# A change to a kernel

A Trainium2 kernel in Tile for eight cores. Each change is traced through the code before it is run; then its result is given, and at the end why.

## The inputs

From the reference program:

~~~python
kernel_name = 'mk_conv_attn_hybrid_d2_conv_nhwc256_r2_eed214'
~~~

The reference program's inputs, by name, type and shape, before any split over the cores:

~~~text
x: bfloat16 [4, 48, 48, 128]
L0_conv_sin: bfloat16 [48, 48, 16]
L0_conv_cos: bfloat16 [48, 48, 16]
L0_conv_mask: bfloat16 [8, 2304, 2304]
L0_conv_Wq: bfloat16 [128, 128]
L0_conv_bq: bfloat16 [128]
L0_conv_Wk: bfloat16 [128, 128]
L0_conv_bk: bfloat16 [128]
L0_conv_Wv: bfloat16 [128, 128]
L0_conv_bv: bfloat16 [128]
L0_conv_dw_w: bfloat16 [5, 5, 1, 128]
L0_conv_dw_b: bfloat16 [128]
L0_conv_Wo: bfloat16 [128, 128]
L0_conv_bo: bfloat16 [128]
L1_attn_Wq: bfloat16 [128, 128]
L1_attn_bq: bfloat16 [128]
L1_attn_Wk: bfloat16 [128, 128]
L1_attn_bk: bfloat16 [128]
L1_attn_Wv: bfloat16 [128, 128]
L1_attn_bv: bfloat16 [128]
L1_ffn_Wr: bfloat16 [128, 8]
L1_ffn_br: bfloat16 [8]
L1_ffn_W1: bfloat16 [8, 128, 256]
L1_ffn_b1: bfloat16 [8, 256]
L1_ffn_W2: bfloat16 [8, 256, 128]
L1_ffn_b2: bfloat16 [8, 128]
L1_ffn_gamma: bfloat16 [128]
L1_ffn_beta: bfloat16 [128]
~~~

## The kernel

This version passes the check below. Parts that the changes do not touch are left out, as marked.

~~~python
import concourse.bass as bass
import concourse.tile as tile
from concourse import mybir
from concourse.masks import make_identity
DT = mybir.dt
BF = DT.bfloat16
F32 = DT.float32
AF = mybir.ActivationFunctionType
ALU = mybir.AluOpType
AX = mybir.AxisListType
GROUPS = [list(range(8))]
NT = 2304
# ... lines 13 to 19 stand in the diff
        "L0_conv_mask": (ax, None, None),
        "L0_conv_Wq": (None, ax),
# ... lines 22 to 35 stand in the diff
    const = tc.sbuf_pool(name="const", bufs=1)
# ... lines 37 to 111 stand in the diff
                tp = ps.tile([128, 6, 128], BF, name="tp", tag="tp")
                for i in range(6):
                    nc.tensor.transpose(tp[:, i, :], xt[b][:, g * 6 + i, :], ident[:])
                nc.scalar.copy(xT[b][:, :, g * 6:(g + 1) * 6], tp[:].rearrange("c i p -> c p i"))
                for s in range(2):
                    nc.vector.bn_stats(st[:, g * 2 + s, :], tp[:, s * 3:(s + 1) * 3, :].rearrange("c i p -> c (i p)"))
            nc.vector.bn_aggr(mv[:, b, :], st[:].rearrange("p a b -> p (a b)"))
        gm = pp.tile([128, 128], F32, name="gm")
        nc.gpsimd.memset(gm[:], 0.25)
        gmv = gm[:].rearrange("p (g f) -> p g f", f=4)
        nc.gpsimd.affine_select(out=gmv, in_=gmv, compare_op=ALU.is_ge, fill=0.0, base=0,
                                pattern=[[-4, 32], [0, 4]], channel_multiplier=1)
# ... lines 124 to 129 left out
        gps = ps.tile([128, 8], F32, name="gps", tag="small")
        nc.tensor.matmul(gps[:], lhsT=gm[:], rhs=me[:].rearrange("p a b -> p (a b)"), start=True, stop=True)
        ga = pp.tile([128, 2, 4], F32, name="ga")
        nc.vector.tensor_copy(ga[:].rearrange("p a b -> p (a b)"), gps[:])
        vr = pp.tile([128, 4], F32, name="vr")
        nc.vector.tensor_mul(vr[:], ga[:, 0, :], ga[:, 0, :])
        nc.vector.tensor_sub(vr[:], ga[:, 1, :], vr[:])
        rs = pp.tile([128, 4], F32, name="rs")
        nc.scalar.activation(rs[:], vr[:], AF.Ln, bias=eps5[:])
        nc.scalar.activation(rs[:], rs[:], AF.Exp, scale=-0.5)
        nmr = pp.tile([128, 4], F32, name="nmr")
        nc.vector.tensor_mul(nmr[:], ga[:, 0, :], rs[:])
        nc.vector.tensor_scalar_mul(nmr[:], nmr[:], -1.0)
# ... lines 143 to 347 stand in the diff
    tn = ct([128, 18, 128], BF, "tn")
    tnT = ct([128, NT], BF, "tnT")
    VB = ct([128, 18, 130], BF, "VB")
    QP = ct([128, 1152], BF, "QP")
    T2o = ct([128, 9, 128], F32, "T2o")
    def small_ln(pool, src, ntile, out_fn, eps, name):
        mvv = pool.tile([128, ntile, 2], F32, name=name + "mv")
        for i in range(ntile):
            stt = pool.tile([128, 6], F32, name=name + "st", tag=name + "st", bufs=4)
            nc.vector.bn_stats(stt[:], src[:, i, :])
            nc.vector.bn_aggr(mvv[:, i, :], stt[:])
        r = pool.tile([128, ntile], F32, name=name + "r")
        nc.scalar.activation(r[:], mvv[:, :, 1], AF.Ln, bias=eps[:])
        nc.scalar.activation(r[:], r[:], AF.Exp, scale=-0.5)
        nm = pool.tile([128, ntile], F32, name=name + "nm")
        nc.vector.tensor_mul(nm[:], mvv[:, :, 0], r[:])
        nc.vector.tensor_scalar_mul(nm[:], nm[:], -1.0)
        for i in range(ntile):
            out_fn(i, nm[:, i:i + 1], r[:, i:i + 1])
    with tc.sbuf_pool(name="p2", bufs=1) as pp, tc.psum_pool(name="p2ps", bufs=2) as ps:
        wqk = pp.tile([128, 3, 128], BF, name="wqk")
        nc.gpsimd.dma_start(out=wqk[:, 0, :], in_=ins["L1_attn_Wq"][:, :])
        nc.gpsimd.dma_start(out=wqk[:, 1, :], in_=ins["L1_attn_Wk"][:, :])
        nc.gpsimd.dma_start(out=wqk[:, 2, :], in_=ins["L1_attn_Wv"][:, :])
        brw = pp.tile([1, 2, 128], BF, name="brw")
        nc.gpsimd.dma_start(out=brw[:, 0, :], in_=ins["L1_attn_bq"][:].unsqueeze(0))
        nc.gpsimd.dma_start(out=brw[:, 1, :], in_=ins["L1_attn_bv"][:].unsqueeze(0))
        wT = pp.tile([128, 2, 128], BF, name="wT")
        tp = ps.tile([128, 2, 128], BF, name="tpw", tag="tp")
        for k in range(2):
            nc.tensor.transpose(tp[:, k, :], wqk[:, k, :], ident[:])
        nc.vector.tensor_copy(wT[:], tp[:])
        gp = ps.tile([128, 128], F32, name="gp", tag="mm")
        nc.tensor.matmul(gp[:], lhsT=wT[:, 0, :], rhs=wT[:, 1, :], start=True, stop=True)
        G = pp.tile([128, 128], BF, name="G")
        nc.vector.tensor_copy(G[:], gp[:])
        bq = pp.tile([128, 1], BF, name="bq")
        bp = ps.tile([128, 1], F32, name="bp", tag="mm")
        nc.tensor.matmul(bp[:], lhsT=brw[:, 0, :], rhs=ones[0:1, 0:1], start=True, stop=True)
        nc.vector.tensor_copy(bq[:], bp[:])
        bp2 = ps.tile([128, 1], F32, name="bp2", tag="mm")
# ... lines 389 to 391 left out
        bvp = ps.tile([128, 128], F32, name="bvp", tag="mm")
        nc.tensor.matmul(bvp[:], lhsT=ones[0:1, :], rhs=brw[:, 1, :], start=True, stop=True)
        bvb = pp.tile([128, 128], F32, name="bvb")
        nc.vector.tensor_copy(bvb[:], bvp[:])
        RL = pp.tile([8, NT], F32, name="RL")
        RB = pp.tile([8, NT], BF, name="RB")
        AT = pp.tile([128, NT], BF, name="AT")
        for g in range(6):
            sl = slice(g * 384, (g + 1) * 384)
            nc.scalar.activation(RL[:, sl], LT[:, sl], AF.Ln)
            nc.scalar.activation(RB[:, sl], RL[:, sl], AF.Exp, scale=-1.0)
            bc = ps.tile([128, 384], F32, name="bc", tag="mm")
            nc.tensor.matmul(bc[:], lhsT=E8[:].rearrange("p a b -> p (a b)"), rhs=RB[:, sl], start=True, stop=True)
            nc.vector.tensor_tensor(AT[:, sl], OT[:, sl], bc[:], ALU.mult)
            tt = ps.tile([128, 3, 128], F32, name="tt", tag="tt")
            for i in range(3):
                k = g * 3 + i
                nc.tensor.matmul(tt[:, i, :], lhsT=AT[:, k * 128:(k + 1) * 128], rhs=wo[:], start=True, stop=True)
            nc.vector.tensor_add(T[:, g * 3:(g + 1) * 3, :], tt[:], XR[:, g * 3:(g + 1) * 3, :])
        def ln1(i, nm, r):
            if i % 2 == 0:
                nc.scalar.activation(tn[:, i, :], T[:, i, :], AF.Identity, bias=nm, scale=r)
            else:
                nc.vector.tensor_scalar(tn[:, i, :], T[:, i, :], r, nm, ALU.mult, ALU.add)
        small_ln(pp, T, 18, ln1, eps5, "l1")
        for g in range(3):
            tp = ps.tile([128, 6, 128], BF, name="tp2", tag="tp")
# ... lines 419 to 427 stand in the diff
            vp = ps.tile([128, 3, 128], F32, name="vp", tag="tt")
            for i in range(3):
# ... lines 430 to 436 stand in the diff
            m = pp.tile([128, 3, 3], F32, name="m")
            for j in range(3):
                q = QP[:, (g * 3 + j) * 128:(g * 3 + j + 1) * 128]
                for c in range(2):
                    a = s1p.tile([128, 1024], F32, name="a")
                    for e in range(2):
                        c0 = c * 1024 + e * 512
                        nc.tensor.matmul(a[:, e * 512:(e + 1) * 512], lhsT=q, rhs=tnT[:, c0:c0 + 512], start=True, stop=True)
                    nc.vector.reduce_max(m[:, j, c:c + 1], a[:], axis=AX.X)
            a = s1p.tile([128, 4, 256], F32, name="a")
            for j in range(3):
                q = QP[:, (g * 3 + j) * 128:(g * 3 + j + 1) * 128]
                nc.tensor.matmul(a[:, j, :], lhsT=q, rhs=tnT[:, 2048:2304], start=True, stop=True)
            nc.vector.reduce_max(m[:, :, 2], a[:, 0:3, :], axis=AX.X)
            m2 = pp.tile([128, 3], F32, name="m2")
            nc.vector.reduce_max(m2[:], m[:], axis=AX.X)
            D = pp.tile([128, 3, 128], BF, name="D")
            for j in range(3):
                nc.vector.tensor_scalar(D[:, j, :], ident[:], m2[:, j:j + 1], -1.0, ALU.mult, ALU.mult)
            P = pp.tile([128, 18, 384], BF, name="P")
            pv = pvp.tile([128, 3, 130], F32, name="pv")
            for i in range(18):
                st = stp.tile([128, 384], F32, name="st")
                nc.tensor.matmul(st[:], lhsT=tnT[:, i * 128:(i + 1) * 128], rhs=QP[:, g * 384:(g + 1) * 384], start=True, stop=False)
                nc.tensor.matmul(st[:], lhsT=ones[:], rhs=D[:].rearrange("p a b -> p (a b)"), start=False, stop=True)
                nc.scalar.activation(P[:, i, :], st[:], AF.Exp)
                for j in range(3):
                    nc.tensor.matmul(pv[:, j, 0:129], lhsT=P[:, i, j * 128:(j + 1) * 128], rhs=VB[:, i, 0:129],
                                     start=(i == 0 and j == 0), stop=i == 17, skip_group_check=True)
            rl = pp.tile([128, 3, 1], F32, name="rl")
            nc.vector.reciprocal(rl[:], pv[:, :, 128:129])
            for j in range(3):
                nc.vector.scalar_tensor_tensor(T2o[:, g * 3 + j, :], pv[:, j, 0:128], rl[:, j, :], T2o[:, g * 3 + j, :], ALU.mult, ALU.add)
    u = ct([128, 9, 128], F32, "u")
    ub = ct([128, 9, 128], BF, "ub")
    uT = ct([128, 1152], BF, "uT")
    with tc.sbuf_pool(name="p4", bufs=1) as pp, tc.psum_pool(name="p4ps", bufs=2) as ps:
        W1 = pp.tile([128, 8, 256], BF, name="W1")
        nc.gpsimd.dma_start(out=W1[:], in_=ins["L1_ffn_W1"][:, :, :].rearrange("e d f -> d e f"))
        W2 = pp.tile([128, 8, 2, 128], BF, name="W2")
        nc.gpsimd.dma_start(out=W2[:], in_=ins["L1_ffn_W2"][:, :, :].rearrange("e (k p) d -> p e k d", p=128))
        b1r = pp.tile([16, 128], BF, name="b1r")
        nc.gpsimd.dma_start(out=b1r[:], in_=ins["L1_ffn_b1"][:, :].rearrange("e (k p) -> (e k) p", p=128))
        b2r = pp.tile([1, 8, 128], BF, name="b2r")
        nc.gpsimd.dma_start(out=b2r[:], in_=ins["L1_ffn_b2"][:, :].unsqueeze(0))
        gbr = pp.tile([1, 2, 128], BF, name="gbr")
        nc.gpsimd.dma_start(out=gbr[:, 0, :], in_=ins["L1_ffn_gamma"][:].unsqueeze(0))
        nc.gpsimd.dma_start(out=gbr[:, 1, :], in_=ins["L1_ffn_beta"][:].unsqueeze(0))
        wrb = pp.tile([128, 8], BF, name="wrb")
        nc.gpsimd.dma_start(out=wrb[:], in_=ins["L1_ffn_Wr"][:, :])
# ... lines 487 to 489 left out
        nc.gpsimd.dma_start(out=brb[:], in_=ins["L1_ffn_br"][:].unsqueeze(0))
        br = pp.tile([1, 8], F32, name="br")
        nc.gpsimd.tensor_copy(br[:], brb[:])
        b1p = ps.tile([128, 16], BF, name="b1p", tag="tp")
        nc.tensor.transpose(b1p[:], b1r[:], ident[0:16, 0:16])
        b1 = pp.tile([128, 8, 2], F32, name="b1")
        nc.vector.tensor_copy(b1[:].rearrange("p a b -> p (a b)"), b1p[:])
        gbp = ps.tile([128, 2, 128], F32, name="gbp", tag="mm")
        for k in range(2):
            nc.tensor.matmul(gbp[:, k, :], lhsT=ones[0:1, :], rhs=gbr[:, k, :], start=True, stop=True)
        gb = pp.tile([128, 2, 128], F32, name="gb")
        nc.vector.tensor_copy(gb[:], gbp[:])
        def ln2(i, nm, r):
            if i % 2 == 0:
                nc.scalar.activation(u[:, i, :], T2o[:, i, :], AF.Identity, bias=nm, scale=r)
            else:
                nc.vector.tensor_scalar(u[:, i, :], T2o[:, i, :], r, nm, ALU.mult, ALU.add)
        small_ln(pp, T2o, 9, ln2, eps5, "l2")
        nc.vector.tensor_copy(ub[:], u[:])
        sp = ps.tile([128, 1], F32, name="sp", tag="mm")
# ... lines 510 to 514 left out
        with tc.collective(replica_groups=GROUPS, shared_outs=[sall[:]], sems=1) as cc:
            (recv,) = cc.sems
            n = cc.remote_dma_broadcast_einops(sall[:], ssum[:], remote_sem=recv, repeat="R p c -> S p R c")
            cc.wait_inc(recv, n, acquire=[sall[:]])
        for g in range(3):
            tp = ps.tile([128, 3, 128], BF, name="tp3", tag="tp")
# ... lines 521 to 531 left out
        nc.tensor.matmul(lp[:], lhsT=onesf[0:1, 0:5], rhs=br[:], start=False, stop=True)
        def softmax(src, np_, w, name, scale=None):
            mxx = pp.tile([np_, 1], F32, name=name + "m")
            nc.vector.reduce_max(mxx[:], src, axis=AX.X)
# ... lines 536 to 538 left out
            nc.scalar.activation(e[:], src, AF.Exp, bias=mxx[:], accum_out=s[:])
# ... lines 540 to 543 left out
        sel = pp.tile([5, 2], F32, name="sel")
        nc.vector.tensor_copy(sel[:, 0:1], identf[0:5, 4:5])
        nc.vector.tensor_scalar(sel[:, 1:2], identf[0:5, 4:5], -float(NT), float(NT), ALU.mult, ALU.add)
        rp = ps.tile([1, 2, 8], F32, name="rp", tag="mm")
        for k in range(2):
            nc.tensor.matmul(rp[:, k, :], lhsT=sel[:, k:k + 1], rhs=rw[:], start=True, stop=True)
# ... lines 550 to 553 left out
        nc.vector.tensor_scalar(sc[:], sc[:], 1440.0, 1.0, ALU.mult, ALU.min)
# ... lines 555 to 560 left out
        wp = ps.tile([128, 2], F32, name="wp", tag="mm")
        nc.tensor.matmul(wp[:], lhsT=onesf[0:1, :], rhs=tw[:], start=True, stop=True)
# ... lines 563 to 569 left out
        for k in range(2):
            e = nc.vector.value_load(mi8[0:1, k:k + 1], min_val=0, max_val=7)
            nc.vector.tensor_copy(W1s[:, k:k + 1, :], W1[:, bass.ds(e, 1), :])
            nc.vector.tensor_copy(b1s[:, k:k + 1, :], b1[:, bass.ds(e, 1), :])
            nc.vector.tensor_scalar_mul(W2s[:, k:k + 1], W2[:, bass.ds(e, 1)], twb[:, k:k + 1])
            nc.vector.tensor_scalar_mul(b2t[:, k:k + 1, :], b2r[:, bass.ds(e, 1), :], twb[0:1, k:k + 1])
        nc.vector.tensor_add(b2s[:], b2t[:, 0, :], b2t[:, 1, :])
        HT = pp.tile([128, 4, 1152], BF, name="HT")
        for g in range(3):
            for f in range(4):
                hp = ps.tile([128, 384], F32, name="hp", tag="hp")
                nc.tensor.matmul(hp[:], lhsT=W1s[:, f // 2, (f % 2) * 128:(f % 2 + 1) * 128], rhs=uT[:, g * 384:(g + 1) * 384], start=True, stop=True)
                nc.scalar.activation(HT[:, f, g * 384:(g + 1) * 384], hp[:], AF.Gelu, bias=b1s[:, f // 2, f % 2:f % 2 + 1])
        R = pp.tile([128, 9, 128], F32, name="R")
        for g in range(3):
            yp = ps.tile([128, 3, 128], F32, name="yp", tag="mm")
            for i in range(3):
# ... lines 587 to 589 left out
                nc.tensor.matmul(yp[:, i, :], lhsT=ones[0:1, :], rhs=b2s[:], start=False, stop=True)
            nc.vector.tensor_add(R[:, g * 3:(g + 1) * 3, :], yp[:], u[:, g * 3:(g + 1) * 3, :])
        Z = pp.tile([128, 9, 128], F32, name="Z")
        def ln3(i, nm, r):
            nc.vector.tensor_scalar(Z[:, i, :], R[:, i, :], r, nm, ALU.mult, ALU.add)
        small_ln(pp, R, 9, ln3, eps5, "l3")
        mine = pp.tile([128, 9, 128], BF, name="mine")
        nc.vector.tensor_mul(Z[:], Z[:], gb[:, 0:1, :].to_broadcast([128, 9, 128]))
        nc.vector.tensor_add(mine[:], Z[:], T2o[:])
        every = pp.tile([128, 8, 1152], BF, name="every")
        with tc.collective(replica_groups=GROUPS, shared_outs=[every[:]], sems=1) as cc:
            (recv,) = cc.sems
            n = cc.remote_dma_broadcast_einops(every[:], mine[:].rearrange("p a b -> p (a b)"), remote_sem=recv, repeat="R p f -> S p R f")
            cc.wait_inc(recv, n, acquire=[every[:]])
        for r in range(8):
# ... lines 605 to 609 stand in the diff
~~~

## The check

Each version is built for the chip and then run in the instruction-level simulator with its race detector on. The run must end, and the outputs must be finite and agree with the reference within bounds. A version can fail by a data race, a semaphore race, a deadlock, NaN or inf, wrong values, a read of memory that it has not written, or a refusal by the build. The simulator fills memory that was never written with NaN and refuses most reads of bytes that still belong to an earlier tile. Tile gives a tile its slot at its first write; tiles of one tag take their slots in the order in which the code first writes them, while other ready work may be reordered; a deadlock over slots is found when the kernel is built. The race detector takes semaphore waits and drains, with what follows from them, as order. Queue order serves between TensorE's matmuls and transposes, except in the row-tile case below; on another engine it does not order a compute instruction's write after an earlier compute instruction's read, whatever the distance. It also counts as data races, when nothing orders them, two engines on one PSUM bank and 32-partition quadrant, reads included; two matmuls from different row tiles of one tiling mode into one bank and quadrant; and two Pool instructions in which different Q7 cores both read or both write the same 16 partitions, the cores being counted from each operand's start partition. A wait on an engine's compute instruction covers its earlier compute instructions. Most reads of SBUF or PSUM bytes last written under another tensor's name are refused, padding included.

## Change 1, to the kernel above

~~~diff
--- before.py
+++ after.py
@@ -13,7 +13,10 @@
 RT = 63
 NTL = 37
 NPAD = RT * NTL
-NKM = 6
+NKM = 4
+NKP = 3
+NQ = 4
+PIECES = [(0, 2016), (2016, 2304)]
 def input_shard_spec():
     ax = ("core_a", "core_b", "hbm")
     return {
@@ -22,14 +25,16 @@
         "L0_conv_Wk": (None, ax),
         "L0_conv_bq": (ax,),
         "L0_conv_bk": (ax,),
+        "L0_conv_Wv": (None, ax),
+        "L0_conv_bv": (ax,),
+        "L0_conv_dw_w": (None, None, None, ax),
+        "L0_conv_dw_b": (ax,),
     }
 def kernel(tc, ins, outs):
     nc = tc.nc
     pid = nc.partition_id()
     half = pid % 2
     bo = pid // 2
-    oth = nc.s_assert_within(pid + 1 - 2 * half, 0, 7)
-    nhalf = nc.s_assert_within(1 - half, 0, 1)
     x = ins["x"]
     xf = x[:, :, :, :].rearrange("b h w c -> (b h w) c")
     outf = outs[0][:, :, :, :].rearrange("b h w c -> (b h w) c")
@@ -37,75 +42,104 @@
     cp = const.__enter__()
     dram = tc.tile_pool(name="dram", bufs=1, space=bass.MemoryType.DRAM)
     dp = dram.__enter__()
-    def ct(shape, dtype, name):
+    def cct(shape, dtype, name):
         return cp.tile(shape, dtype, name=name)
-    ident = ct([128, 128], BF, "ident")
+    ident = cct([128, 128], BF, "ident")
     make_identity(nc, ident[:])
-    identf = ct([128, 128], F32, "identf")
+    identf = cct([128, 128], F32, "identf")
     nc.gpsimd.tensor_copy(identf[:], ident[:])
-    ones = ct([128, 128], BF, "ones")
+    ones = cct([128, 128], BF, "ones")
     nc.gpsimd.memset(ones[:], 1.0)
-    onesf = ct([128, 128], F32, "onesf")
+    onesf = cct([128, 128], F32, "onesf")
     nc.gpsimd.memset(onesf[:], 1.0)
-    eps5 = ct([128, 1], F32, "eps5")
+    eps5 = cct([128, 1], F32, "eps5")
     nc.gpsimd.memset(eps5[:], 1e-5)
-    KM = [ct([128, NT], BF, f"km{j}") for j in range(NKM)]
-    VA = ct([128, 18, 4, 32], BF, "va")
-    QX = ct([128, NPAD], BF, "qx")
-    dmask = ct([128, 4, RT], BF, "dmask")
-    Osb = ct([128, NPAD], BF, "osb")
-    XR = ct([128, 18, 128], F32, "xr")
-    sendO = dp.tile([8, 16, NT], BF, name="sendO")
-    sendL = dp.tile([8, NT], BF, name="sendL")
+    KM = [cct([128, NT], BF, f"km{j}") for j in range(NKM)]
+    KP = [cct([128, 2, NT], BF, f"kp{j}") for j in range(NKP)]
+    Q1 = [cct([128, 2, 2, 32], BF, f"q1{j}") for j in range(NQ)]
+    Q2 = [cct([128, 2, 4, 32], BF, f"q2{j}") for j in range(NQ)]
+    VA = cct([128, 18, 4, 32], BF, "va")
+    C = cct([128, NPAD + 1], BF, "c")
+    QX1 = cct([128, 2, NPAD + 1], BF, "qx1")
+    bm = cct([128, 4], F32, "bm")
+    Osb = cct([128, NPAD], BF, "osb")
+    LPo = cct([128, NT], BF, "LPo")
+    OT = cct([128, NT], BF, "OT")
+    LT = cct([8, NT], BF, "LT")
+    sendP = dp.tile([8, 16, NT], BF, name="sendP")
+    sendO = [dp.tile([8, 16, n1 - n0], BF, name=f"sendO{j}") for j, (n0, n1) in enumerate(PIECES)]
+    sendL = [dp.tile([8, n1 - n0], BF, name=f"sendL{j}") for j, (n0, n1) in enumerate(PIECES)]
     mask = ins["L0_conv_mask"]
-    def load_mask(t):
+    def load_km(t):
         n0 = t * RT
         r = min(RT, NT - n0)
         nc.sync.dma_start(out=KM[t % NKM][65:65 + r, :], in_=mask[0, n0:n0 + r, :])
-    with tc.sbuf_pool(name="pro", bufs=1) as pp, tc.sbuf_pool(name="pro2", bufs=2) as pp2, \
-            tc.psum_pool(name="props", bufs=2) as ps:
-        xt = [pp.tile([128, 18, 128], BF, name=f"xt{b}") for b in range(4)]
+    def load_kp(t):
+        n0 = t * RT
+        for s in range(2):
+            m0 = n0 + 32 * s
+            r = min(32, NT - m0)
+            for p in range(2):
+                nc.sync.dma_start(out=KP[t % NKP][64 * s + 32:64 * s + 32 + r, p, :], in_=mask[0, m0:m0 + r, :])
+    pro = tc.sbuf_pool(name="pro", bufs=1)
+    pp = pro.__enter__()
+    with tc.sbuf_pool(name="pro2", bufs=2) as pp2, tc.psum_pool(name="props", bufs=2) as ps:
+        xt = [pp2.tile([128, 18, 128], BF, name=f"xt{b}", bufs=1) for b in range(4)]
         qs = [nc.sync, nc.scalar, nc.sync, nc.scalar]
         for b in range(4):
             qs[b].dma_start(out=xt[b][:], in_=xf[b * NT:(b + 1) * NT, :].rearrange("(p i) c -> p i c", i=18))
+        sc2 = pp2.tile([128, 2, 18, 16], BF, name="sc2", bufs=1)
+        for k, nm in enumerate(("L0_conv_cos", "L0_conv_sin")):
+            nc.gpsimd.dma_start(out=sc2[:, k], in_=ins[nm][:, :, :].rearrange("h w d -> (h w) d").rearrange("(p i) d -> p i d", i=18))
         wsm = pp.tile([128, 2, 16], BF, name="wsm")
-        nc.gpsimd.dma_start(out=wsm[:, 0, :], in_=ins["L0_conv_Wq"][:, :])
-        nc.gpsimd.dma_start(out=wsm[:, 1, :], in_=ins["L0_conv_Wk"][:, :])
+        nc.scalar.dma_start(out=wsm[:, 0, :], in_=ins["L0_conv_Wq"][:, :])
+        nc.scalar.dma_start(out=wsm[:, 1, :], in_=ins["L0_conv_Wk"][:, :])
+        brow = pp.tile([1, 4, 16], BF, name="brow")
+        for k, nm in enumerate(("L0_conv_bq", "L0_conv_bk", "L0_conv_bv", "L0_conv_dw_b")):
+            nc.scalar.dma_start(out=brow[:, k, :], in_=ins[nm][:].unsqueeze(0))
         wvh = pp.tile([128, 16], BF, name="wvh")
-        nc.gpsimd.dma_start(out=wvh[:], in_=ins["L0_conv_Wv"][:, bass.ds(pid * 16, 16)])
-        sc2 = pp.tile([128, 18, 2, 16], BF, name="sc2")
-        nc.gpsimd.dma_start(out=sc2[:, :, 0, :], in_=ins["L0_conv_cos"][:, :, :].rearrange("h w d -> (h w) d").rearrange("(p i) d -> p i d", i=18))
-        nc.gpsimd.dma_start(out=sc2[:, :, 1, :], in_=ins["L0_conv_sin"][:, :, :].rearrange("h w d -> (h w) d").rearrange("(p i) d -> p i d", i=18))
-        brow = pp.tile([1, 2, 16], BF, name="brow")
-        nc.gpsimd.dma_start(out=brow[:, 0, :], in_=ins["L0_conv_bq"][:].unsqueeze(0))
-        nc.gpsimd.dma_start(out=brow[:, 1, :], in_=ins["L0_conv_bk"][:].unsqueeze(0))
-        WA = pp.tile([128, 4, 16], BF, name="WA")
-        BR = pp.tile([1, 2, 4, 16], BF, name="BR")
+        nc.scalar.dma_start(out=wvh[:], in_=ins["L0_conv_Wv"][:, :])
+        dww = pp.tile([25, 16], BF, name="dww")
+        nc.scalar.dma_start(out=dww[:], in_=ins["L0_conv_dw_w"][:, :, :, :].rearrange("a b o c -> (a b o) c"))
+        WB = pp.tile([128, 2, 4, 2, 4, 16], BF, name="WB")
+        nc.gpsimd.memset(WB[:], 0.0)
+        WVP = pp.tile([128, 4, 2, 4, 16], BF, name="WVP")
+        nc.gpsimd.memset(WVP[:], 0.0)
+        wr4 = pp.tile([128, 2, 2, 16], BF, name="wr4")
+        BR = pp.tile([1, 4, 8, 16], BF, name="BR")
+        br4 = pp.tile([1, 2, 2, 16], BF, name="br4")
         def rot4(dst, src, eng):
-            eng.tensor_copy(dst[:, 0, :], src[:, 0, :])
-            eng.tensor_scalar_mul(dst[:, 2, :], src[:, 1, :], 0.25)
-            for a, s, f in ((1, 0, 1.0), (3, 1, 0.25)):
-                d2 = dst[:, a, :].rearrange("p (i two) -> p i two", two=2)
+            for s, f in ((0, 1.0), (1, 0.25)):
+                eng.tensor_scalar_mul(dst[:, 0, s, :], src[:, s, :], f)
+                d2 = dst[:, 1, s, :].rearrange("p (i two) -> p i two", two=2)
                 s2 = src[:, s, :].rearrange("p (i two) -> p i two", two=2)
                 eng.tensor_scalar_mul(d2[:, :, 0], s2[:, :, 1], -f)
                 eng.tensor_scalar_mul(d2[:, :, 1], s2[:, :, 0], f)
-        rot4(WA, wsm, nc.gpsimd)
-        rot4(BR[:, 0], brow, nc.gpsimd)
-        nc.gpsimd.tensor_copy(BR[:, 1], BR[:, 0])
-        bps = ps.tile([128, 1], F32, name="bps", tag="small")
-        nc.tensor.matmul(bps[:], lhsT=BR[:].rearrange("p a b c -> p (a b c)"), rhs=ones[0:1, 0:1], start=True, stop=True)
-        bcol = pp.tile([128, 1], F32, name="bcol")
-        nc.vector.tensor_copy(bcol[:], bps[:])
-        sc8 = pp.tile([128, 18, 4, 32], BF, name="sc8")
-        nc.gpsimd.tensor_copy(sc8[:], sc2[:].rearrange("p i a d -> p i (a d)").unsqueeze(2).to_broadcast([128, 18, 4, 32]))
-        CS = pp.tile([128, 128, 18], BF, name="CS")
-        for g in range(3):
-            tp = ps.tile([128, 6, 128], BF, name="tp", tag="tp")
-            for i in range(6):
-                nc.tensor.transpose(tp[:, i, :], sc8[:, g * 6 + i].rearrange("p a d -> p (a d)"), ident[:])
-            nc.vector.tensor_copy(CS[:, :, g * 6:(g + 1) * 6], tp[:].rearrange("c i p -> c p i"))
+        rot4(wr4, wsm, nc.vector)
+        rot4(br4, brow, nc.vector)
+        for b in range(4):
+            nc.vector.tensor_copy(WB[:, :, b, :, b, :], wr4[:])
+        for r in range(2):
+            nc.vector.tensor_copy(BR[:, r].rearrange("p (s b) d -> p s b d", s=2), br4[:, r].unsqueeze(2).to_broadcast([1, 2, 4, 16]))
+        nc.vector.tensor_copy(BR[:, 2], brow[:, 2:3, :].to_broadcast([1, 8, 16]))
+        nc.vector.tensor_copy(BR[:, 3], brow[:, 3:4, :].to_broadcast([1, 8, 16]))
+        bps = ps.tile([128, 4], F32, name="bps", tag="small")
+        for k in range(4):
+            nc.tensor.matmul(bps[:, k:k + 1], lhsT=BR[:, k].rearrange("p a b -> p (a b)"), rhs=ones[0:1, 0:1], start=True, stop=True)
+        bcol = pp.tile([128, 5], F32, name="bcol")
+        nc.vector.tensor_copy(bcol[:, 0:4], bps[:])
+        nc.vector.tensor_add(bcol[:, 4:5], bcol[:, 2:3], bcol[:, 3:4])
+        CS = [pp2.tile([128, 128, 18], BF, name=f"CS{k}", bufs=1) for k in range(2)]
+        for k in range(2):
+            sc8 = pp2.tile([128, 18, 8, 16], BF, name="sc8")
+            nc.vector.tensor_copy(sc8[:], sc2[:, k].unsqueeze(2).to_broadcast([128, 18, 8, 16]))
+            for g in range(3):
+                tp = ps.tile([128, 6, 128], BF, name="tp", tag="tp")
+                for i in range(6):
+                    nc.tensor.transpose(tp[:, i, :], sc8[:, g * 6 + i].rearrange("p a d -> p (a d)"), ident[:])
+                nc.scalar.copy(CS[k][:, :, g * 6:(g + 1) * 6], tp[:].rearrange("c i p -> c p i"))
         mv = pp.tile([128, 4, 2], F32, name="mv")
-        xT = [pp.tile([128, 128, 18], BF, name=f"xT{b}") for b in range(4)]
+        xT = [pp2.tile([128, 128, 18], BF, name=f"xT{b}", bufs=1) for b in range(4)]
         for b in range(4):
             st = pp2.tile([128, 6, 6], F32, name="st")
             for g in range(3):
@@ -143,205 +177,223 @@
         xn = pp.tile([128, 4, NT], BF, name="xn")
         for b in range(4):
             nc.vector.tensor_scalar(xn[:, b, :], xT[b][:].rearrange("c p i -> c (p i)"), rs[:, b:b + 1], nmr[:, b:b + 1], ALU.mult, ALU.add)
-        selq = [pp.tile([128, 64], BF, name=f"selq{p}") for p in range(2)]
-        selk = [pp.tile([128, 64], BF, name=f"selk{p}") for p in range(2)]
-        for p in range(2):
-            for sel, o in ((selq, 0), (selk, 32)):
-                nc.gpsimd.memset(sel[p][:], 0.0)
-                for b2 in range(2):
-                    b = 2 * p + b2
-                    for e in range(2):
-                        r0 = b2 * 64 + o + 16 * e
-                        nc.gpsimd.tensor_add(sel[p][:, b * 16:(b + 1) * 16], sel[p][:, b * 16:(b + 1) * 16], ident[:, r0:r0 + 16])
-        T2 = [pp.tile([128, NT], BF, name=f"T2{p}") for p in range(2)]
-        CSf = CS[:].rearrange("c p i -> c (p i)")
-        nc.gpsimd.memset(QX[64:128, :], 1.0)
-        nc.gpsimd.memset(QX[0:64, NT:], 0.0)
+        nc.gpsimd.memset(C[:, NT:], 0.0)
+        nc.gpsimd.memset(QX1[:, :, NT:], 0.0)
         chunks = [(c * 512, min(512, NT - c * 512)) for c in range(5)]
         for c0, cw in chunks:
+            ab = []
+            for r in range(2):
+                pj = ps.tile([128, 512], F32, name=f"pj{r}", tag=f"pj{r}", bufs=1)
+                for b in range(4):
+                    nc.tensor.matmul(pj[:, 0:cw], lhsT=WB[:, r, b].rearrange("p a b d -> p (a b d)"), rhs=xn[:, b, c0:c0 + cw],
+                                     start=b == 0, stop=b == 3)
+                t = pp2.tile([128, 512], F32, name=f"ab{r}")
+                nc.vector.scalar_tensor_tensor(t[:, 0:cw], pj[:, 0:cw], bcol[:, r:r + 1], CS[r][:].rearrange("c p i -> c (p i)")[:, c0:c0 + cw], ALU.add, ALU.mult)
+                ab.append(t)
+            nc.vector.tensor_add(C[:, c0:c0 + cw], ab[0][:, 0:cw], ab[1][:, 0:cw])
+        for p in range(2):
+            for s in range(2):
+                nc.scalar.dma_start(out=QX1[64 * s:64 * s + 32, p, 0:NT], in_=C[32 * p:32 * p + 32, 0:NT])
+        for j in range(NKP):
             for p in range(2):
-                pj = ps.tile([128, 512], F32, name="pj", tag="pj")
-                for b2 in range(2):
-                    nc.tensor.matmul(pj[64 * b2:64 * b2 + 64, 0:cw], lhsT=WA[:].rearrange("p a b -> p (a b)"),
-                                     rhs=xn[:, 2 * p + b2, c0:c0 + cw], start=True, stop=True)
-                nc.vector.scalar_tensor_tensor(T2[p][:, c0:c0 + cw], pj[:, 0:cw], bcol[:], CSf[:, c0:c0 + cw], ALU.add, ALU.mult)
-            pq = ps.tile([64, 512], F32, name="pq", tag="tp")
-            for p in range(2):
-                nc.tensor.matmul(pq[:, 0:cw], lhsT=selk[p][:], rhs=T2[p][:, c0:c0 + cw], start=p == 0, stop=p == 1)
-            nc.scalar.copy(KM[0][0:64, c0:c0 + cw], pq[:, 0:cw])
-            pq2 = ps.tile([64, 512], F32, name="pq2", tag="tp")
-            for p in range(2):
-                nc.tensor.matmul(pq2[:, 0:cw], lhsT=selq[p][:], rhs=T2[p][:, c0:c0 + cw], start=p == 0, stop=p == 1)
-            nc.scalar.copy(QX[0:64, c0:c0 + cw], pq2[:, 0:cw])
+                for s in range(2):
+                    nc.sync.dma_start(out=KP[j][64 * s:64 * s + 32, p, :], in_=C[64 + 32 * p:96 + 32 * p, 0:NT])
+            load_kp(j)
+            nc.scalar.dma_start(out=KM[j][0:64, :], in_=C[64:128, 0:NT])
+            load_km(j)
+        for j in range(NKP, NKM):
+            nc.scalar.dma_start(out=KM[j][0:64, :], in_=C[64:128, 0:NT])
+            load_km(j)
         for j in range(NKM):
             nc.gpsimd.memset(KM[j][64:65, :], -1.0)
-        for j in range(1, NKM):
-            nc.sync.dma_start(out=KM[j][0:64, :], in_=KM[0][0:64, :])
-        for t in range(NKM):
-            load_mask(t)
+        nc.vector.reduce_sum(bm[0:64, :], ident[0:64, 0:64].rearrange("p (b d) -> p b d", d=16), axis=AX.X)
+        nc.vector.reduce_sum(bm[64:128, :], ident[64:128, 64:128].rearrange("p (b d) -> p b d", d=16), axis=AX.X)
+        for j in range(NQ):
+            nc.gpsimd.memset(Q1[j][:], 0.0)
+            nc.gpsimd.memset(Q2[j][:], 0.0)
+            for s in range(2):
+                nc.gpsimd.tensor_copy(Q1[j][64 * s + 32:64 * s + 64].rearrange("p a b n -> p (a b) n"),
+                                      ident[64 * s + 32:64 * s + 64, 64 * s + 32:64 * s + 64].unsqueeze(1).to_broadcast([32, 4, 32]))
+            nc.gpsimd.tensor_copy(Q2[j][64:128, 0], ident[64:128, 65:97].unsqueeze(1).to_broadcast([64, 4, 32]))
+            nc.gpsimd.tensor_copy(Q2[j][64:128, 1, :, 0:31], ident[64:128, 97:128].unsqueeze(1).to_broadcast([64, 4, 31]))
         nc.gpsimd.memset(VA[:], 0.0)
         nc.gpsimd.memset(VA[:, :, :, 16:17], 1.0)
         for b in range(4):
-            pv = ps.tile([128, 18, 16], F32, name="pvv", tag="pj")
+            pv = ps.tile([128, 18, 16], F32, name="pvv", tag="tp")
             for i in range(18):
                 nc.tensor.matmul(pv[:, i, :], lhsT=xn[:, b, i * 128:(i + 1) * 128], rhs=wvh[:], start=True, stop=True)
             nc.scalar.copy(VA[:, :, b, 0:16], pv[:])
-        nc.gpsimd.memset(dmask[:], 0.0)
         for b in range(4):
-            nc.gpsimd.tensor_copy(dmask[64:128, b, :], ident[64:128, 65:128])
-            nc.gpsimd.tensor_add(dmask[0:64, b, 0:16], dmask[0:64, b, 0:16], ident[0:64, b * 16:(b + 1) * 16])
-        dsum = pp.tile([64, 4], F32, name="dsum")
-        nc.vector.reduce_sum(dsum[:], dmask[0:64, :, 0:16], axis=AX.X)
-        nc.gpsimd.tensor_copy(dmask[0:64, :, :], dsum[:].unsqueeze(2).to_broadcast([64, 4, RT]))
-        wv = pp.tile([128, 128], BF, name="wv")
-        nc.gpsimd.dma_start(out=wv[:], in_=ins["L0_conv_Wv"][:, :])
-        wo = ct([128, 128], BF, "wo")
-        nc.gpsimd.dma_start(out=wo[:], in_=ins["L0_conv_Wo"][:, :])
-        rows = pp.tile([1, 3, 128], BF, name="rows")
-        nc.gpsimd.dma_start(out=rows[:, 0, :], in_=ins["L0_conv_bv"][:].unsqueeze(0))
-        nc.gpsimd.dma_start(out=rows[:, 1, :], in_=ins["L0_conv_dw_b"][:].unsqueeze(0))
-        nc.gpsimd.dma_start(out=rows[:, 2, :], in_=ins["L0_conv_bo"][:].unsqueeze(0))
-        dww = pp.tile([25, 128], BF, name="dww")
-        nc.gpsimd.dma_start(out=dww[:], in_=ins["L0_conv_dw_w"][:, :, :, :].rearrange("a b o c -> (a b o) c"))
-        cps = ps.tile([128, 2], F32, name="cps", tag="small")
-        for k in range(2):
-            nc.tensor.matmul(cps[:, k:k + 1], lhsT=rows[:, k, :], rhs=ones[0:1, 0:1], start=True, stop=True)
-        bcols = pp.tile([128, 3], F32, name="bcols")
-        nc.vector.tensor_copy(bcols[:, 0:2], cps[:])
-        nc.vector.tensor_add(bcols[:, 2:3], bcols[:, 0:1], bcols[:, 1:2])
+            nc.gpsimd.tensor_copy(WVP[:, b, :, b, :], wvh[:].unsqueeze(1).to_broadcast([128, 2, 16]))
+        dw8 = pp.tile([25, 8, 16], BF, name="dw8")
+        nc.gpsimd.tensor_copy(dw8[:], dww[:].unsqueeze(1).to_broadcast([25, 8, 16]))
         wps = ps.tile([128, 32], BF, name="wps", tag="small")
-        nc.tensor.transpose(wps[:, 0:25], dww[:], ident[0:25, 0:25])
-        dwT = pp.tile([128, 25], F32, name="dwT")
-        nc.vector.tensor_copy(dwT[:], wps[:, 0:25])
-        DG = pp.tile([128, 25, 128], BF, name="DG")
-        for k in range(25):
-            nc.gpsimd.tensor_scalar_mul(DG[:, k, :], ident[:], dwT[:, k:k + 1])
-        xno = pp.tile([128, NT], BF, name="xno")
-        nc.gpsimd.tensor_copy(xno[:].unsqueeze(1), xn[:, bass.ds(bo, 1), :])
-        VP = pp.tile([128, 52, 52], BF, name="VP")
+        nc.tensor.transpose(wps[:, 0:25], dw8[:].rearrange("p a d -> p (a d)"), ident[0:25, 0:25])
+        dwT = pp.tile([128, 6, 5], F32, name="dwT")
+        nc.gpsimd.memset(dwT[:, 5, :], 0.0)
+        nc.vector.tensor_copy(dwT[:, 0:5, :].rearrange("p a b -> p (a b)"), wps[:, 0:25])
+        DG = pp.tile([128, 3, 5, 64], BF, name="DG")
+        for s in range(2):
+            r = slice(64 * s, 64 * s + 64)
+            for j in range(3):
+                nc.gpsimd.tensor_mul(DG[r, j], ident[r, 64 * s:64 * s + 64].unsqueeze(1).to_broadcast([64, 5, 64]),
+                                     dwT[r, 2 * j + s, :].unsqueeze(2).to_broadcast([64, 5, 64]))
+        VP = pp.tile([128, 53, 52], BF, name="VP")
         nc.gpsimd.memset(VP[:], 0.0)
-        LP = pp.tile([128, NT], BF, name="LP")
+        LPs = pp.tile([128, 1152], BF, name="LPs")
+    def lepe_items(stp):
+        out = []
         for c in range(6):
-            pj = ps.tile([128, 8, 48], F32, name="pj2", tag="pj")
-            nc.tensor.matmul(pj[:].rearrange("p a b -> p (a b)"), lhsT=wv[:], rhs=xno[:, c * 384:(c + 1) * 384], start=True, stop=True)
-            nc.scalar.activation(VP[:, 2 + c * 8:10 + c * 8, 2:50], pj[:], AF.Identity, bias=bcols[:, 0:1])
-        for c in range(6):
-            pj = ps.tile([128, 8, 48], F32, name="pj3", tag="pj")
-            for k in range(25):
-                ky, kx = divmod(k, 5)
-                nc.tensor.matmul(pj[:], lhsT=DG[:, k, :], rhs=VP[:, c * 8 + ky:c * 8 + ky + 8, kx:kx + 48], start=k == 0, stop=k == 24)
-            nc.scalar.activation(LP[:, c * 384:(c + 1) * 384], pj[:].rearrange("p a b -> p (a b)"), AF.Identity, bias=bcols[:, 2:3])
-        LPo = pp.tile([128, NT], BF, name="LPo")
-        nc.gpsimd.tensor_copy(LPo[:, 0:1152], LP[:, bass.ds(half * 1152, 1152)])
-        nc.gpsimd.tensor_copy(LPo[:, 1152:], LP[:, bass.ds(nhalf * 1152, 1152)])
+            box = []
+            def vproj(b, c=c, box=box):
+                if b == 0:
+                    box.append(stp.tile([128, 8, 48], F32, name="lv", tag="st"))
+                pj = box[0]
+                nc.tensor.matmul(pj[:].rearrange("p a b -> p (a b)"), lhsT=WVP[:, b].rearrange("p a b d -> p (a b d)"),
+                                 rhs=xn[:, b, c * 384:(c + 1) * 384], start=b == 0, stop=b == 3)
+                if b == 3:
+                    nc.scalar.activation(VP[0:64, 2 + c * 8:10 + c * 8, 2:50], pj[0:64], AF.Identity, bias=bcol[0:64, 2:3])
+                    nc.scalar.activation(VP[64:128, 1 + c * 8:9 + c * 8, 2:50], pj[64:128], AF.Identity, bias=bcol[64:128, 2:3])
+            out += [lambda b=b, f=vproj: f(b) for b in range(4)]
+        for q in range(3):
+            box = []
+            def conv(k, q=q, box=box):
+                if k == 0:
+                    box.append(stp.tile([128, 8, 48], F32, name="lc", tag="st"))
+                pj = box[0]
+                j, kx = divmod(k, 5)
+                for c in range(2):
+                    y0 = 24 * c + 8 * q + 2 * j
+                    nc.tensor.matmul(pj[64 * c:64 * c + 64], lhsT=DG[:, j, kx, :], rhs=VP[:, y0:y0 + 8, kx:kx + 48], start=k == 0, stop=k == 14)
+                if k == 14:
+                    nc.scalar.activation(LPs[:, q * 384:(q + 1) * 384], pj[:].rearrange("p a b -> p (a b)"), AF.Identity, bias=bcol[:, 4:5])
+            out += [lambda k=k, f=conv: f(k) for k in range(15)]
+        def send():
+            for c in range(2):
+                for b in range(4):
+                    for s in range(2):
+                        nc.sync.dma_start(out=sendP[2 * b + s, :, c * 1152:(c + 1) * 1152], in_=LPs[64 * c + 16 * b:64 * c + 16 * b + 16, :])
+            with tc.collective(replica_groups=GROUPS, shared_outs=[LPo[:]], sems=1) as cc:
+                (recv,) = cc.sems
+                n = cc.remote_dma_broadcast_einops(LPo[:], sendP[:], remote_sem=recv, rearrange="R S c n -> S (R c) n")
+                cc.wait_inc(recv, n, acquire=[LPo[:]])
+        out.append(send)
+        return out
+    def exchange(j):
+        n0, n1 = PIECES[j]
+        for b in range(4):
+            for s in range(2):
+                nc.sync.dma_start(out=sendO[j][2 * b + s], in_=Osb[32 * b:32 * b + 16, n0:n1])
+                nc.sync.dma_start(out=sendL[j][2 * b + s:2 * b + s + 1, :], in_=Osb[32 * b + 16:32 * b + 17, n0:n1])
+        with tc.collective(replica_groups=GROUPS, shared_outs=[OT[:, n0:n1], LT[:, n0:n1]], sems=1) as cc:
+            (recv,) = cc.sems
+            n = cc.remote_dma_broadcast_einops(OT[:, n0:n1], sendO[j][:], remote_sem=recv, rearrange="R S c n -> S (R c) n")
+            n += cc.remote_dma_broadcast_einops(LT[:, n0:n1], sendL[j][:], remote_sem=recv, rearrange="R S n -> S R n")
+            cc.wait_inc(recv, n, acquire=[OT[:, n0:n1], LT[:, n0:n1]])
+    with tc.sbuf_pool(name="pt", bufs=2) as ptp, tc.sbuf_pool(name="mxp", bufs=4) as mp, \
+            tc.psum_pool(name="s1", bufs=2) as s1p, tc.psum_pool(name="stp", bufs=3) as stp, \
+            tc.psum_pool(name="pvp", bufs=1) as pvp:
+        MX, MR, P_, PV_ = {}, {}, {}, {}
+        def build_q(t):
+            n0 = t * RT
+            q1, q2 = Q1[t % NQ], Q2[t % NQ]
+            for s in range(2):
+                r = slice(64 * s, 64 * s + 32)
+                nc.gpsimd.tensor_mul(q1[r], QX1[r, :, n0 + 32 * s:n0 + 32 * s + 32].unsqueeze(2).to_broadcast([32, 2, 2, 32]),
+                                     bm[r, 0:2].unsqueeze(1).unsqueeze(3).to_broadcast([32, 2, 2, 32]))
+            nc.gpsimd.tensor_mul(q2[0:64], C[0:64, n0:n0 + 64].rearrange("p (s n) -> p s n", s=2).unsqueeze(2).to_broadcast([64, 2, 4, 32]),
+                                 bm[0:64, :].unsqueeze(1).unsqueeze(3).to_broadcast([64, 2, 4, 32]))
+        def s1_item(t, c):
+            w = 512 if c < 4 else 256
+            if c == 0:
+                MX[t] = mp.tile([128, 2, 5], F32, name="mx")
+            a = s1p.tile([128, 2, 512], F32, name="s1")
+            for s in range(2):
+                for p in range(2):
+                    nc.tensor.matmul(a[64 * p:64 * p + 64, s, 0:w], lhsT=Q1[t % NQ][64 * s:64 * s + 64, p].rearrange("p b n -> p (b n)"),
+                                     rhs=KP[t % NKP][64 * s:64 * s + 64, p, c * 512:c * 512 + w], start=True, stop=True)
+            nc.vector.reduce_max(MX[t][:, :, c], a[:, :, 0:w], axis=AX.X)
+            if c == 4:
+                MR[t] = mp.tile([128, 2], F32, name="m2")
+                nc.vector.reduce_max(MR[t][:], MX[t][:], axis=AX.X)
+                if t + NKP < NTL:
+                    load_kp(t + NKP)
+        def tr_item(t):
+            tr = stp.tile([2, 128], F32, name="tr", tag="st")
+            nc.tensor.transpose(tr[:], MR[t][:], identf[:])
+            mr = mp.tile([2, 128], BF, name="mr")
+            nc.scalar.copy(mr[:], tr[:])
+            nc.sync.dma_start(out=Q2[t % NQ][64:65].rearrange("o s b n -> o s (b n)"), in_=mr[:])
+        def st_item(t, k):
+            if k == 0:
+                P_[t] = ptp.tile([128, 18, 2, 4, 32], BF, name="P")
+            a = stp.tile([128, 2, 256], F32, name="st")
+            for j in range(2):
+                i = 2 * k + j
+                nc.tensor.matmul(a[:, j, :], lhsT=KM[t % NKM][:, i * 128:(i + 1) * 128], rhs=Q2[t % NQ][:].rearrange("p s b n -> p (s b n)"), start=True, stop=True)
+            nc.scalar.activation(P_[t][:, 2 * k:2 * k + 2].rearrange("p i s b n -> p i (s b n)"), a[:], AF.Exp)
+            if k == 8 and t + NKM < NTL:
+                load_km(t + NKM)
+        def pv_item(t, k):
+            if k == 0:
+                PV_[t] = pvp.tile([128, 2, 32], F32, name="pv")
+            pv = PV_[t]
+            for i in (2 * k, 2 * k + 1):
+                for b in range(4):
+                    nc.tensor.matmul(pv[32 * b:32 * b + 32], lhsT=VA[:, i, b, :], rhs=P_[t][:, i, :, b, :], start=i == 0, stop=i == 17)
+            if k == 8:
+                nc.scalar.copy(Osb[:, t * RT:(t + 1) * RT], pv[:].rearrange("p s n -> p (s n)")[:, 0:RT])
+                if t in PIECE_AT:
+                    exchange(PIECE_AT[t])
+        PIECE_AT = {-(-n1 // RT) - 1: j for j, (n0, n1) in enumerate(PIECES)}
+        LAG = 2
+        build_q(0)
+        build_q(1)
+        lep = lepe_items(stp)
+        with tc.manual_schedule(engines={mybir.EngineType.PE}):
+            fifo = []
+            for t in range(NTL + LAG):
+                if t + 2 < NTL:
+                    build_q(t + 2)
+                for c in range(5):
+                    if t < NTL:
+                        s1_item(t, c)
+                    if c == 1 and 1 <= t <= NTL:
+                        tr_item(t - 1)
+                    if t >= 3:
+                        for _ in range(1):
+                            if lep:
+                                lep.pop(0)()
+                    if t >= LAG:
+                        for k in (2 * c, 2 * c + 1):
+                            if k < 9:
+                                st_item(t - LAG, k)
+                                fifo.append((t - LAG, k))
+                                if len(fifo) > 3:
+                                    pv_item(*fifo.pop(0))
+            while fifo:
+                pv_item(*fifo.pop(0))
+    pro.__exit__(None, None, None)
+    late = tc.sbuf_pool(name="late", bufs=1)
+    lp_ = late.__enter__()
+    def ct(shape, dtype, name):
+        return lp_.tile(shape, dtype, name=name)
+    XR = ct([128, 18, 128], F32, "xr")
+    wo = ct([128, 128], BF, "wo")
+    nc.gpsimd.dma_start(out=wo[:], in_=ins["L0_conv_Wo"][:, :])
+    bor = ct([1, 128], BF, "bor")
+    nc.gpsimd.dma_start(out=bor[:], in_=ins["L0_conv_bo"][:].unsqueeze(0))
+    with tc.sbuf_pool(name="xrp", bufs=1) as pp, tc.psum_pool(name="xrps", bufs=2) as ps:
         xo = pp.tile([128, 18, 128], BF, name="xo")
-        nc.sync.dma_start(out=xo[:, 0:9, :], in_=xf[bass.ds(pid * 1152, 1152), :].rearrange("(i p) c -> p i c", p=128))
-        nc.sync.dma_start(out=xo[:, 9:18, :], in_=xf[bass.ds(oth * 1152, 1152), :].rearrange("(i p) c -> p i c", p=128))
+        nc.gpsimd.dma_start(out=xo[:], in_=xf[bass.ds(bo * NT, NT), :].rearrange("(i p) c -> p i c", p=128))
         for g in range(6):
             pj = ps.tile([128, 3, 128], F32, name="pj4", tag="pj")
             for i in range(3):
                 k = g * 3 + i
                 nc.tensor.matmul(pj[:, i, :], lhsT=LPo[:, k * 128:(k + 1) * 128], rhs=wo[:], start=True, stop=False)
-                nc.tensor.matmul(pj[:, i, :], lhsT=ones[0:1, :], rhs=rows[:, 2, :], start=False, stop=False)
+                nc.tensor.matmul(pj[:, i, :], lhsT=ones[0:1, :], rhs=bor[:], start=False, stop=False)
                 nc.tensor.matmul(pj[:, i, :], lhsT=ident[:], rhs=xo[:, k, :], start=False, stop=True)
             nc.scalar.copy(XR[:, g * 3:(g + 1) * 3, :], pj[:])
-    with tc.sbuf_pool(name="qt", bufs=4) as qp, tc.sbuf_pool(name="pt", bufs=2) as ptp, \
-            tc.sbuf_pool(name="mxp", bufs=4) as mp, \
-            tc.psum_pool(name="s1", bufs=1) as s1p, tc.psum_pool(name="stp", bufs=2) as stp:
-        Q = {}
-        MX = {}
-        def build_q(t):
-            Q[t] = qp.tile([128, 4, RT], BF, name="q")
-            nc.gpsimd.tensor_mul(Q[t][:], QX[:, t * RT:(t + 1) * RT].unsqueeze(1).to_broadcast([128, 4, RT]), dmask[:])
-        def pass1(t):
-            q = Q[t][:].rearrange("p b n -> p (b n)")
-            km = KM[t % NKM]
-            lh = [q[:, 0:126], q[:, 126:252]]
-            MX[t] = mp.tile([126, 2, 4], F32, name="mx")
-            m = MX[t]
-            def item(k):
-                if k in (0, 2):
-                    p = k // 2
-                    a = s1p.tile([126, 1024], F32, name="s1a")
-                    for c in range(2):
-                        nc.tensor.matmul(a[:, c * 512:(c + 1) * 512], lhsT=lh[p], rhs=km[:, c * 512:(c + 1) * 512], start=True, stop=True)
-                    nc.vector.reduce_max(m[:, p, 0:1], a[:], axis=AX.X)
-                elif k in (1, 3):
-                    p = k // 2
-                    a = s1p.tile([126, 512], F32, name="s1b")
-                    nc.tensor.matmul(a[:], lhsT=lh[p], rhs=km[:, 1024:1536], start=True, stop=True)
-                    nc.vector.reduce_max(m[:, p, 1:2], a[:], axis=AX.X)
-                elif k == 4:
-                    a = s1p.tile([126, 2, 512], F32, name="s1a")
-                    for p in range(2):
-                        nc.tensor.matmul(a[:, p, :], lhsT=lh[p], rhs=km[:, 1536:2048], start=True, stop=True)
-                    nc.vector.reduce_max(m[:, :, 2], a[:], axis=AX.X)
-                else:
-                    a = s1p.tile([126, 2, 256], F32, name="s1b")
-                    for p in range(2):
-                        nc.tensor.matmul(a[:, p, :], lhsT=lh[p], rhs=km[:, 2048:2304], start=True, stop=True)
-                    nc.vector.reduce_max(m[:, :, 3], a[:], axis=AX.X)
-                    m2 = mp.tile([126, 2], F32, name="m2")
-                    nc.vector.reduce_max(m2[:], m[:], axis=AX.X)
-                    tr = stp.tile([2, 126], F32, name="tr", tag="st")
-                    nc.tensor.transpose(tr[:], m2[:], identf[0:126, 0:126])
-                    mr = mp.tile([2, 126], BF, name="mr")
-                    nc.scalar.copy(mr[:], tr[:])
-                    nc.sync.dma_start(out=Q[t][64:65].rearrange("o (p b) n -> o p (b n)", p=2), in_=mr[:])
-            return [lambda k=k: item(k) for k in range(6)]
-        def pass2(t):
-            q = Q[t][:].rearrange("p b n -> p (b n)")
-            km = KM[t % NKM]
-            P = ptp.tile([128, 18, 4, RT], BF, name="P")
-            pv = s1p.tile([128, RT], F32, name="pv")
-            def pvm(i):
-                for b in range(4):
-                    nc.tensor.matmul(pv[32 * b:32 * b + 32, :], lhsT=VA[:, i, b, :], rhs=P[:, i, b, :], start=i == 0, stop=i == 17)
-            def item(k):
-                if k <= 4:
-                    nm = 4 if k < 4 else 2
-                    a = stp.tile([128, 4, 256], F32, name="st")
-                    for j in range(nm):
-                        i = 4 * k + j
-                        nc.tensor.matmul(a[:, j, 0:252], lhsT=km[:, i * 128:(i + 1) * 128], rhs=q, start=True, stop=True)
-                    nc.scalar.activation(P[:, 4 * k:4 * k + nm].rearrange("p i b n -> p i (b n)"), a[:, 0:nm, 0:252], AF.Exp)
-                if k >= 1:
-                    for i in range(4 * (k - 1), min(18, 4 * k)):
-                        pvm(i)
-                if k == 5:
-                    nc.scalar.copy(Osb[:, t * RT:(t + 1) * RT], pv[:])
-                    if t + NKM < NTL:
-                        load_mask(t + NKM)
-            return [lambda k=k: item(k) for k in range(6)]
-        build_q(0)
-        build_q(1)
-        LAG = 2
-        for t in range(NTL + LAG):
-            if t + 2 < NTL:
-                build_q(t + 2)
-            i1 = pass1(t) if t < NTL else []
-            i2 = pass2(t - LAG) if t >= LAG else []
-            for k in range(6):
-                if i1:
-                    i1[k]()
-                if i2:
-                    i2[k]()
-    for b in range(4):
-        for s in range(2):
-            S = 2 * b + s
-            for h in range(2):
-                c0 = 1152 * h
-                d0 = 1152 * (h ^ s)
-                eng = nc.sync if h == 0 else nc.scalar
-                eng.dma_start(out=sendO[S, :, d0:d0 + 1152], in_=Osb[32 * b:32 * b + 16, c0:c0 + 1152])
-                eng.dma_start(out=sendL[S:S + 1, d0:d0 + 1152], in_=Osb[32 * b + 16:32 * b + 17, c0:c0 + 1152])
-    OT = ct([128, NT], BF, "OT")
-    LT = ct([8, NT], BF, "LT")
-    with tc.collective(replica_groups=GROUPS, shared_outs=[OT[:], LT[:]], sems=1) as cc:
-        (recv,) = cc.sems
-        n = cc.remote_dma_broadcast_einops(OT[:], sendO[:], remote_sem=recv, rearrange="R S c n -> S (R c) n")
-        n += cc.remote_dma_broadcast_einops(LT[:], sendL[:], remote_sem=recv, rearrange="R S n -> S R n")
-        cc.wait_inc(recv, n, acquire=[OT[:], LT[:]])
     E8 = ct([8, 8, 16], BF, "E8")
     nc.gpsimd.tensor_copy(E8[:], ident[0:8, 0:8].unsqueeze(2).to_broadcast([8, 8, 16]))
     T = ct([128, 18, 128], F32, "T")
@@ -419,9 +471,11 @@
             for i in range(6):
                 nc.tensor.transpose(tp[:, i, :], tn[:, g * 6 + i, :], ident[:])
             nc.scalar.copy(tnT[:, g * 768:(g + 1) * 768], tp[:].rearrange("p a b -> p (a b)"))
+        tnO = pp.tile([128, 1152], BF, name="tnO")
+        nc.vector.tensor_copy(tnO[:], tnT[:, bass.ds(half * 1152, 1152)])
         for g in range(3):
             qp_ = ps.tile([128, 384], F32, name="qp", tag="mm")
-            nc.tensor.matmul(qp_[:], lhsT=G[:], rhs=tnT[:, g * 384:(g + 1) * 384], start=True, stop=True)
+            nc.tensor.matmul(qp_[:], lhsT=G[:], rhs=tnO[:, g * 384:(g + 1) * 384], start=True, stop=True)
             nc.vector.tensor_scalar_add(QP[:, g * 384:(g + 1) * 384], qp_[:], gcol[:])
         nc.gpsimd.memset(VB[:, :, 128:129], 1.0)
         for g in range(6):
@@ -430,7 +484,7 @@
                 k = g * 3 + i
                 nc.tensor.matmul(vp[:, i, :], lhsT=tnT[:, k * 128:(k + 1) * 128], rhs=wqk[:, 2, :], start=True, stop=True)
             nc.scalar.copy(VB[:, g * 3:(g + 1) * 3, 0:128], vp[:])
-        nc.gpsimd.tensor_add(T2o[:], T[:, 0:9, :], bvb[:].unsqueeze(1).to_broadcast([128, 9, 128]))
+        nc.gpsimd.tensor_add(T2o[:], T[:, bass.ds(half * 9, 9), :], bvb[:].unsqueeze(1).to_broadcast([128, 9, 128]))
     with tc.sbuf_pool(name="p3", bufs=2) as pp, tc.psum_pool(name="p3s1", bufs=2) as s1p, \
             tc.psum_pool(name="p3st", bufs=2) as stp, tc.psum_pool(name="p3pv", bufs=1) as pvp:
         for g in range(3):
@@ -605,5 +659,6 @@
             eng = nc.sync if r % 2 == 0 else nc.scalar
             eng.dma_start(out=outf[r * 1152:(r + 1) * 1152, :].rearrange("(i p) c -> p i c", p=128),
                           in_=every[:, r, :].rearrange("p (i c) -> p i c", c=128))
+    late.__exit__(None, None, None)
     dram.__exit__(None, None, None)
     const.__exit__(None, None, None)
~~~

### Trace

1. Hunks in order.
 - Constants: NKM 6→4; new NKP=3, NQ=4, PIECES; Wv, bv and dw now sharded.
 - Const pool: KM×4, KP×3, persistent Q1×4 and Q2×4, C, QX1, bm, LPo, OT, LT; DRAM sendP, sendO, sendL.
 - Prologue: xt, CS, xT move to pro2; WB, BR, WVP are new.
 - Projection: tags pj0 and pj1, C, copies into QX1, KP and KM, identity parts of Q1 and Q2, DG, VP.
 - Main loop: build_q, s1, tr, st, pv and lepe items, exchanges; PE order is manual.
 - Late pool, XR, tnO, and T2o with a dynamic half.

2. PSUM in the main loop. s1 is [128,2,512] F32, two banks ×2 = 4. Tag st is [128,2,256] F32, one bank ×3 = 3. pv is 1. That is 8 of 8. In props, tp 2, small 2, pj0 1 and pj1 1 make 6. Both fit.

3. SBUF. Const is about 88 KB (KM 18432, KP 27648, C 4664, QX1 9328, VA 4608, Osb/LPo/OT/LT about 18.5 KB, rest small). pro is about 34 KB, with xn 18432 the largest. pro2 is about 65 KB. The prologue reaches about 187 KB. The late pool is about 49 KB and p4 about 54 KB, giving about 191 KB. The Trainium skill's SBUF page gives about 208 KiB (212992 bytes) usable, so both phases fit.

4. Do the row tiles in s1_item share a bank? The operands are `Q1[...][64 * s:64 * s + 64, p]`, so s chooses the row tile. The output is `a[64 * p:64 * p + 64, s, 0:w]`, and one s plane is 512 F32 = 2 KiB, so each s has its own bank. p selects different quadrants. No collision.

5. Accumulation groups. pv writes quadrant b with `start=i == 0`; lepe conv writes 64-partition halves, each with its own start. The Trainium skill's PSUM page makes the zero region bank × quadrant, so neither clears the other. K=128 throughout.

6. Can the long-lived lc tile starve tag st? It lives across 15 pops, one per c. The other two slots serve st and tr, which ACT releases. Slots come from a free pool, so the PE order can proceed. At most one lepe tile is open at a time, since items pop in order.

7. Mask rows. Trip 0: KP rows 32..63 and 96..127 are fully loaded, and KM rows 65..127 get 63 rows. Last tile t=36: n0=2268, s=1 has m0=2300, r=4; rows above keep tile 33's finite data, and only discarded columns select them. C and QX1 reach 2268+64=2332=NPAD+1, zeroed past NT. QX1's partitions 32..63 and 96..127 are not read before NT, since build_q uses only 64s..64s+32. No unwritten read.

8. Reload order. `load_kp(t + NKP)` follows the last s1 read of tile t; `load_km(t + NKM)` follows k==8 of st_item for tile t. With KM slot t%4, tile t+4 replaces t only after its reads. Good.

9. Q1 slots. build_q(t+2) in trip t writes Q1[(t+2)%4], last read by s1_item(t-2) in trip t-2, earlier in code order. Good.

10. Q2 slots. Is the same lifetime long enough for Q2? The reader is `rhs=Q2[t % NQ]` in st_item, called as `st_item(t - LAG, k)` with LAG=2. In trip t, `build_q(t + 2)` runs first and writes `q2[0:64]` with q2 = Q2[(t+2)%4].
 - Trip 2: build_q(4) writes Q2[0][0:64] from C[:, 252:316]; then st_item(0, 0..8) reads Q2[0].
 - Trip 10: build_q(12) writes Q2[0]; st_item(8, ·) reads Q2[0].
 - Trip 34: build_q(36) writes Q2[0]; st_item(32, ·) reads Q2[0].
 - Trips 35 to 38 build nothing, so tiles 33..36 are right.
 (t+2) − (t−2) = 4 = NQ, so the two are always the same slot.

11. Does anything separate them? The old code made a new `qp.tile` per t, so a slot was handed on only after the previous tile's readers; the new Q2 is four fixed const tiles, and that release goes with the removed pool. Tile tracks a read after a write in the order of the code, so st_item(0) is made to wait for build_q(4) and receives tile 4's queries. This is synchronised, hence no race and no deadlock: the write waits for readers of the previous contents, s1 items do not use Q2, and build_q depends on C only.

12. What results. Rows 65..127 of Q2 are fixed selectors and KM holds tile 0's mask; row 64 still holds tile 0's maxima, since tr_item(4) runs in trip 5. So tiles 0..32 compute exp(q(n+252)·k + mask(n) − max(n)). The numbers are finite, and the normaliser, taken from the ones column of VA, is consistent with the wrong weights. 2079 of 2304 queries use queries 252 positions on. How far the output moves depends on the scale of the scores against the mask, on Wo, and on the residual; the inputs' scale and the bound are not printed.

13. Remaining operands. q1, QX1 and bm share partitions `r`; DG, ident and dwT likewise. Pool reads only SBUF. dwT row 5 is zeroed for the missing ky=5. VP's highest row read is 44+8=52 of 53. `tr` is [2,128] F32 from an F32 input, and mr's (p b n) order matches Q2's b = 2p+b.

14. Pieces. PIECE_AT gives tiles 31 and 36: 32·63=2016 is exactly the first piece. Every destination gets the full batch in natural order, and `tnO` and `T2o` use half consistently. The 70 lepe items, one per c from trip 3, end by trip 16, before pro closes and before LPo is read.

15. Weighing. Space, banks, masks and exchanges close. The certain fault is step 10: Q2's four slots are one short, so nearly all first-layer attention uses the wrong queries on every schedule. The forecast is wrong values; the doubt is whether weak scores keep the error within the bound.

Verdict before the run: it gives wrong values (chance of passing: 24 in 100).

### Result

The version produced NaN or inf.

~~~text
concourse.bass_interp.WorkerFailure: Worker process crashed during simulation: 1 (exit code 1), 2 (exit code 1), 3 (exit code 1), 4 (exit code 1), 5 (exit code 1), 6 (exit code 1), 7 (exit code 1), 8 (exit code 1)
Worker 1 raised bass_rust.NonfiniteError: dt.float32@st_794_set:[[512, 128], [1, 512]]_acted has 95 nonfinite elements, 0.14495849609375%
(The other workers' errors are in this exception's `raised`, and on stderr.)
~~~

## Trying a fix

Step 10 found it: `build_q(t + 2)` refills the `Q2` slot that `st_item(t - LAG, k)` reads. The non-finite 95 of 128 × 512 in `st_794_set` are likely `AF.Exp` overflows, later queries against row 64's older maxima. The rotation must cover five tiles.

~~~diff
--- before.py
+++ after.py
@@ -16,5 +16,5 @@
 NKM = 4
 NKP = 3
-NQ = 4
+NQ = 5
 PIECES = [(0, 2016), (2016, 2304)]
 def input_shard_spec():
~~~

With five slots, trip t builds tile t+2 while tiles t-2 to t+1 keep theirs; the refilled slot was last read for tile t-3, in the previous trip. Q1 and Q2 grow by 768 bytes per partition together, which fits. The remaining risk is a hidden fault: discarded query 63 has a masked maximum but an unmasked exponent, which overflows if the mask is very negative, and the later stages have not run yet. Chance of passing: 70 in 100.

The patched version passed the check.

The run bears out the cause: with `NQ = 5` alone changed, the check passes; the patched version was not run on a chip. This cures the fault, since each tile's queries stay until `st_item` has read them. It gives up 768 bytes per partition; the 256 of them for `Q1` are not needed. Calling `build_q(t + 2)` after trip t's `st_item` calls would mend it too. The forecast's risk about query 63 did not show.

## Why change 1 failed

The deciding rule comes from Tile's tracking of reads and writes: the reader of a fixed tile gets the latest write before it in the order of the code. Before the change `qp.tile` made a new tile for each t, so a slot was handed on only after the old tile's readers, later ones in the code included. On a chip: this is program order enforced by waits, so a chip would also use the wrong queries, whether or not any element overflows (not run).

The trace in hindsight. Steps 10 and 11 reached the cause, and their indices and step 12's counts recount correctly: 33 tiles, 2079 queries, an offset of 4·63 = 252. The last 27 of them, from n = 2052, get the zeroed padding of `C` and not another query, which step 12 passes over. Step 12 went wrong with "The numbers are finite". It wrote the exponent as `exp(q(n+252)·k + mask(n) − max(n))` and did not ask whether it stays at or below zero.

The printed code answers that. `MR[t]` is reduced from scores made with `Q1[t % NQ]`, whose queries are tile t's own, while `st_item` multiplies by another tile's. Nothing else clamps the input of `AF.Exp`. The sound conclusion was "unbounded, so inf is possible", and inf would stop the run before any output comparison. Step 12 admitted that the input scale was not printed, which supports neither "finite" nor a forecast of wrong values over one of NaN or inf. Step 15 carried the assumption into its ranking.

Step 5's "K=128 throughout" is false for `s1_item`, whose operands have 64 partitions, and for the one-row matmuls on `bor`; its conclusion rests on separate quadrants and not on K, so it holds. Step 9 is right: a tile's Q1 is written in trip t−2 and last read in trip t, so three slots would do and four are enough. Three slips change no conclusion. Step 1 calls `BR` new, but the old code had a smaller one. Step 11 says that `build_q` depends on `C` only, but it also reads `QX1` and `bm`. In step 13 the slice of `VP` ends at 52, so the highest row read is 51.

To carry over. When per-tile buffers become a fixed ring, count the slots from the earliest write to the last read in code order. If a softmax operand is overwritten but its maximum is not, treat the exp as unbounded.
